# A change to a kernel

A Trainium2 kernel in Tile. Each change is traced through the code before it is run; then its result is given, and at the end why.

## The inputs

From the reference program:

~~~python
kernel_name = 'mk_flamingo_gated_d1_seqx_r4_439fe1'
~~~

The reference program's inputs, by name, type and shape:

~~~text
x: float32 [8, 256, 512]
ctx_2048: float32 [8, 256, 512]
g_xattn: float32 [1]
g_ffn: float32 [1]
L0_xattn_Wq: float32 [1024, 512]
L0_xattn_Wk: float32 [512, 128]
L0_xattn_Wv: float32 [512, 128]
L0_xattn_Wsk: float32 [512, 128]
L0_xattn_Wsv: float32 [512, 128]
L0_xattn_Wo: float32 [512, 512]
L0_ffn_w_router: float32 [512, 128]
L0_ffn_w_gate: float32 [512, 2048]
L0_ffn_w_up: float32 [512, 2048]
L0_ffn_w_down: float32 [256, 512]
L0_ffn_amplitudes: float32 [128, 8, 2]
L0_ffn_expert_scale: float32 [128]
L0_ffn_shared_w_gate: float32 [512, 512]
L0_ffn_shared_w_up: float32 [512, 512]
L0_ffn_shared_w_down: float32 [512, 512]
~~~

## The kernel

This version passes the check below. Lines that stand in the diff are not repeated here, as marked.

~~~python
from contextlib import ExitStack
import concourse.bass as bass
import concourse.tile as tile
from concourse import mybir
from concourse._compat import with_exitstack
from concourse.masks import make_identity
F32 = mybir.dt.float32
I32 = mybir.dt.int32
AF = mybir.ActivationFunctionType
ALU = mybir.AluOpType
AX = mybir.AxisListType
P = 128
B, T, HID = 8, 256, 512
NT = T // P
NC = HID // P
H, HK, D = 32, 8, 16
G = H // HK
NPAIR = HK // 2
Q = 32
NB = T // Q
NW = 3
WIN = 64
COLS = NW * 2 * Q
NK, I = 8, 256
NK2 = NK // 2
E, TOPK = 128, 4
SI = 512
NSI = SI // P
LN_EPS, EPS = 1e-5, 1e-8
MASKED = 1e32
@with_exitstack
def gated_block(
    ctx: ExitStack,
    tc: tile.TileContext,
    x: bass.AP,
    context_t: bass.AP,
    g_xattn: bass.AP,
    g_ffn: bass.AP,
    wq: bass.AP,
    wk: bass.AP,
    wv: bass.AP,
    wsk: bass.AP,
    wsv: bass.AP,
    wo: bass.AP,
    w_router: bass.AP,
    w_gate: bass.AP,
    w_up: bass.AP,
    w_down: bass.AP,
    amplitudes: bass.AP,
    expert_scale: bass.AP,
    sw_gate: bass.AP,
    sw_up: bass.AP,
    sw_down: bass.AP,
    out: bass.AP,
):
    nc = tc.nc
    const = ctx.enter_context(tc.tile_pool(name="const", bufs=1))
    one = ctx.enter_context(tc.tile_pool(name="one", bufs=1))
    two = ctx.enter_context(tc.tile_pool(name="two", bufs=2))
# ... lines 60 to 115 stand in the diff
    nc.vector.tensor_scalar(
        odd_i, rows_i, D, D.bit_length() - 1, op0=ALU.bitwise_and, op1=ALU.logical_shift_right
    )
    kmask = const.tile([P, 2], F32, tag="kmask", name="kmask")
    nc.vector.tensor_copy(kmask[:, 1:2], odd_i)
    nc.vector.tensor_scalar(
        kmask[:, 0:1], kmask[:, 1:2], -1.0, 1.0, op0=ALU.mult, op1=ALU.add
    )
    dist = const.tile([P, NW * Q], F32, tag="dist", name="dist")
    slope = const.tile([P, 1], F32, tag="slope", name="slope")
    for g in range(G):
        d = dist[g * Q : (g + 1) * Q, :]
        nc.gpsimd.iota(
            d, pattern=[[-1, NW * Q]], base=WIN, channel_multiplier=1,
            allow_small_or_imprecise_dtypes=True,
        )
        nc.gpsimd.affine_select(
            out=d, in_=d, compare_op=ALU.is_ge, fill=MASKED, base=WIN,
            pattern=[[-1, NW * Q]], channel_multiplier=1,
        )
        nc.gpsimd.affine_select(
            out=d, in_=d, compare_op=ALU.is_ge, fill=MASKED, base=-1,
            pattern=[[1, NW * Q]], channel_multiplier=-1,
        )
        nc.gpsimd.memset(slope[g * Q : (g + 1) * Q, :], 2.0 ** (-8.0 * g / H))
# ... lines 141 to 209 stand in the diff
                nc.tensor.matmul(
                    pk[:, s, :], lhsT=w_sb[:, c, :], rhs=src[:, c, :],
                    start=(c == 0), stop=(c == NC - 1),
                )
        for par in range(2):
            for s in range(2):
                nc.scalar.activation(
                    kT[:, par, :, s, :], pk[:, s, :].rearrange("p (b k) -> p b k", k=Q),
# ... lines 218 to 224 stand in the diff
                g = 2 * g2 + j
                for c in range(2 * NC):
                    nc.tensor.matmul(
                        pq[:, j, :], lhsT=wq_sb[:, c, g * P : (g + 1) * P],
# ... lines 229 to 272 stand in the diff
            pr = three.tile([P, NPAIR, COLS], F32, tag="pr", name=f"pr_{n}")
            nmax = small.tile([P, NPAIR], F32, tag="nmax", name=f"nm_{n}")
            den = small.tile([P, NPAIR], F32, tag="den", name=f"dn_{n}")
# ... lines 276 to 282 stand in the diff
                )
                nc.scalar.activation(
                    pr[:, p, lo:], pr[:, p, lo:], AF.Exp,
                    bias=nmax[:, p : p + 1], scale=-1.0, accum_out=den[:, p : p + 1],
                )
            probs[u], dens[u] = pr, den
        def divide(u):
            par, qb = u
            lo = first_col(qb)
            rden = small.tile([P, NPAIR], F32, tag="rden", name=f"rd_{b}_{par}_{qb}")
            nc.vector.reciprocal(rden, dens.pop(u))
            for p in range(NPAIR):
                nc.gpsimd.tensor_scalar(
                    probs[u][:, p, lo:], probs[u][:, p, lo:], rden[:, p : p + 1], 1.0,
                    op0=ALU.mult, op1=ALU.mult,
                )
# ... lines 299 to 458 stand in the diff
                gate = ps_gu.tile([P, 2 * I], F32, tag="gu", name=f"gu_{n}_0")
                up = None
                for name in ("wg", "wu"):
                    w_sb = wgu[name, i]
                    if name == "wu":
                        up = ps_gu.tile([P, 2 * I], F32, tag="gu", name=f"gu_{n}_1")
                    for c in range(NC):
                        nc.tensor.matmul(
                            gate if up is None else up, lhsT=hT[:, c, t * P : (t + 1) * P],
                            rhs=w_sb[:, c, :], start=(c == 0), stop=(c == NC - 1),
                        )
                    if name == "wg":
                        if late is not None:
                            late()
                            late = None
                        yield 3.5
                th = two.tile([P, 2 * I], F32, tag="th", name=f"th_{n}")
                nc.scalar.activation(th, gate, AF.Tanh, scale=0.5)
                nc.vector.scalar_tensor_tensor(
                    out=th, in0=th, scalar=1.0, in1=gate, op0=ALU.add, op1=ALU.mult
                )
                def late(t=t, k2=k2, th=th, up=up):
# ... lines 481 to 487 stand in the diff
                            nc.vector.scalar_tensor_tensor(
                                out=mixed[t], in0=part, scalar=cf, in1=mixed[t],
# ... lines 490 to 544 stand in the diff
    "L0_ffn_w_router", "L0_ffn_w_gate", "L0_ffn_w_up", "L0_ffn_w_down",
    "L0_ffn_amplitudes", "L0_ffn_expert_scale",
    "L0_ffn_shared_w_gate", "L0_ffn_shared_w_up", "L0_ffn_shared_w_down",
]
def kernel(**inputs):
    import numpy as np
    import concourse.bacc as bacc
    from concourse.bass_utils import run_bass_kernel_spmd
    nc = bacc.Bacc("TRN2", target_bir_lowering=False, num_devices=1)
    arrays, args = {}, []
    for name in _INS:
# ... lines 556 to 563 stand in the diff
        arrays[f"in_{name}"] = a
        args.append(
            nc.dram_tensor(f"in_{name}", a.shape, mybir.dt.from_np(a.dtype), kind="ExternalInput").ap()
        )
    args.append(nc.dram_tensor("out_0", (B, T, HID), F32, kind="ExternalOutput").ap())
    with tile.TileContext(nc) as tc:
        gated_block(tc, *args)
    r = run_bass_kernel_spmd(nc, [arrays], core_ids=[0])
    return r.results[0]["out_0"]
~~~

## The check

Each version is built for the chip and then run in the instruction-level simulator with its race detector on. The run must end, and the outputs must be finite and agree with the reference within bounds. A version can fail by a data race, a semaphore race, a deadlock, NaN or inf, wrong values, a read of memory that it has not written, or a refusal by the build. The simulator fills memory that was never written with NaN and refuses most reads of bytes that still belong to an earlier tile. Tile gives a tile its slot at its first write; tiles of one tag take their slots in the order in which the code first writes them, while other ready work may be reordered; a deadlock over slots is found when the kernel is built.

## Change 1, to the kernel above

~~~diff
--- before.py
+++ after.py
@@ -60,56 +60,60 @@
     three = ctx.enter_context(tc.tile_pool(name="three", bufs=3))
     small = ctx.enter_context(tc.tile_pool(name="small", bufs=4))
     PS = bass.MemoryType.PSUM
-    ps_gen = ctx.enter_context(tc.tile_pool(name="ps_gen", bufs=5, space=PS))
+    ps_gen = ctx.enter_context(tc.tile_pool(name="ps_gen", bufs=6, space=PS))
     ps_gu = ctx.enter_context(tc.tile_pool(name="ps_gu", bufs=2, space=PS))
-    ps_av = ctx.enter_context(tc.tile_pool(name="ps_av", bufs=1, space=PS))
+    loaded = {}
     def load(b):
         xt = three.tile([P, NT, HID], F32, tag="x", name=f"x_{b}")
-        ctT = two.tile([P, NC, T], F32, tag="aT", name=f"ctT_{b}", bufs=3)
+        ctT = one.tile([P, NC, T], F32, tag="ctT", name=f"ctT_{b}")
         nc.sync.dma_start(xt, x[b].rearrange("(t p) d -> p t d", p=P))
         nc.sync.dma_start(ctT, context_t[b].rearrange("(c p) t -> p c t", p=P))
-        return xt, ctT
-    loaded = {0: load(0)}
+        loaded[b] = xt, ctT
     def weight(src, rows, cols, name, eng):
         t = const.tile([P, rows // P, cols], F32, tag=name, name=name)
         eng.dma_start(t, src.rearrange("(c p) n -> p c n", p=P))
         return t
+    load(0)
     wsk_sb = weight(wsk, HID, HK * D, "wsk", nc.scalar)
     wk_sb = weight(wk, HID, HK * D, "wk", nc.scalar)
+    wq_sb = const.tile([P, 2 * NC, HID], F32, tag="wq", name="wq")
+    for half, eng in enumerate((nc.scalar, nc.sync)):
+        eng.dma_start(
+            wq_sb[:, half * NC : (half + 1) * NC, :],
+            wq[half * HID : (half + 1) * HID].rearrange("(c p) n -> p c n", p=P),
+        )
     wsv_sb = weight(wsv, HID, HK * D, "wsv", nc.scalar)
-    wv_sb = weight(wv, HID, HK * D, "wv", nc.scalar)
-    wq_sb = weight(wq, 2 * HID, HID, "wq", nc.scalar)
-    gates = const.tile([P, 2], F32, tag="gates", name="gates")
-    nc.sync.dma_start(gates[:, 0:1], g_xattn.partition_broadcast(P))
-    nc.sync.dma_start(gates[:, 1:2], g_ffn.partition_broadcast(P))
-    amp = const.tile([E, NK, 2], F32, tag="amp", name="amp")
-    nc.sync.dma_start(amp, amplitudes)
-    escale = const.tile([E, 1], F32, tag="escale", name="escale")
-    nc.sync.dma_start(escale, expert_scale.rearrange("(e o) -> e o", o=1))
-    wo_sb = const.tile([P, 2, 2, HID], F32, tag="wo", name="wo")
-    wo_v = wo.rearrange("(a e par r) n -> e par r a n", a=2, e=2, par=2)
-    for e in range(2):
-        for par in range(2):
-            nc.scalar.dma_start(wo_sb[e * 64 : (e + 1) * 64, par], wo_v[e, par])
-    wr_sb = weight(w_router, HID, E, "wr", nc.sync)
-    sg_sb = weight(sw_gate, HID, SI, "sg", nc.sync)
-    su_sb = weight(sw_up, HID, SI, "su", nc.sync)
-    wgu = {}
-    def load_gu(i):
-        k2 = i % NK2
-        for name, src in (("wg", w_gate), ("wu", w_up)):
-            t = two.tile([P, NC, 2 * I], F32, tag=name, name=f"{name}_{i}")
-            nc.sync.dma_start(
-                t, src.rearrange("(c p) n -> p c n", p=P)[:, :, k2 * 2 * I : (k2 + 1) * 2 * I]
-            )
-            wgu[name, i] = t
-    load_gu(0)
-    wd_sb = weight(w_down, I, HID, "wd", nc.sync)
-    sd_sb = weight(sw_down, SI, HID, "sd", nc.sync)
+    wv_sb = weight(wv, HID, HK * D, "wv", nc.sync)
     ident = const.tile([P, P], F32, tag="ident", name="ident")
     make_identity(nc, ident)
     neghalf = const.tile([P, NT], F32, tag="neghalf", name="neghalf")
     nc.gpsimd.memset(neghalf, -0.5)
+    def norm(xt, tiles, name):
+        n = len(tiles)
+        stats = small.tile([P, NT, 6], F32, tag="stats", name=f"st_{name}")
+        mv = small.tile([P, NT, 2], F32, tag="mv", name=f"mv_{name}")
+        for j, t in enumerate(tiles):
+            nc.vector.bn_stats(stats[:, j, :], xt[:, t, :])
+            nc.vector.bn_aggr(mv[:, j, :], stats[:, j, :])
+        veps = small.tile([P, NT], F32, tag="veps", name=f"ve_{name}")
+        nc.vector.tensor_scalar(veps[:, :n], mv[:, :n, 1], LN_EPS, None, op0=ALU.add)
+        rstd = small.tile([P, NT], F32, tag="rstd", name=f"rs_{name}")
+        nc.gpsimd.tensor_tensor(rstd[:, :n], veps[:, :n], neghalf[:, :n], ALU.pow)
+        xns = []
+        for j, t in enumerate(tiles):
+            xn = two.tile([P, HID], F32, tag="xn", name=f"xn_{name}_{t}")
+            nc.vector.tensor_scalar(
+                xn, xt[:, t, :], mv[:, j, 0:1], rstd[:, j : j + 1],
+                op0=ALU.subtract, op1=ALU.mult,
+            )
+            xns.append(xn)
+        return xns
+    def transposed(dst, src, t, name):
+        pt = ps_gen.tile([P, NC, P], F32, tag="gen", name=f"tr_{name}_{t}")
+        for c in range(NC):
+            nc.tensor.transpose(pt[:, c, :], src[:, c * P : (c + 1) * P], ident)
+        nc.scalar.copy(dst[:, :, t * P : (t + 1) * P], pt)
+    first_normed = norm(loaded[0][0], range(NT), "a0")
     rows_i = const.tile([P, 1], I32, tag="rows_i", name="rows_i")
     nc.gpsimd.iota(rows_i, pattern=[[0, 1]], base=0, channel_multiplier=1)
     odd_i = const.tile([P, 1], I32, tag="odd_i", name="odd_i")
@@ -141,69 +145,71 @@
     nbias = const.tile([P, HK, NW, 2, Q], F32, tag="nbias", name="nbias")
     for kv in range(HK):
         for s in range(2):
-            nc.vector.tensor_scalar(
+            nc.gpsimd.tensor_scalar(
                 nbias[:, kv, :, s, :], dist.rearrange("p (w k) -> p w k", k=Q),
                 slope, 2.0 ** (-8.0 * G * kv / H), op0=ALU.mult, op1=ALU.mult,
             )
-    vbd = const.tile([P, P // Q, NT * 2, NPAIR, G, D], F32, tag="vbd", name="vbd")
-    nc.gpsimd.memset(vbd.rearrange("p a b c g d -> p (a b c g d)"), 0.0)
+    vpad = const.tile([P, NT * 2, (2 * HK + 1) * D], F32, tag="vpad", name="vpad")
+    nc.gpsimd.memset(vpad.rearrange("p a n -> p (a n)"), 0.0)
+    vbd = const.tile([P, P // Q, NT * 2, HK, 2 * D], F32, tag="vbd", name="vbd")
+    gates = const.tile([P, 2], F32, tag="gates", name="gates")
     tg = const.tile([P, 2], F32, tag="tg", name="tg")
-    nc.scalar.activation(tg, gates, AF.Tanh)
-    psq = const.tile([E, NK, 2], F32, tag="psq", name="psq")
-    nc.vector.tensor_mul(psq, amp, amp)
+    wo_sb = const.tile([P, 2, 2, HID], F32, tag="wo", name="wo")
     mix = const.tile([E, NK], F32, tag="mix", name="mix")
-    nc.vector.tensor_add(mix, psq[:, :, 0], psq[:, :, 1])
-    msum = const.tile([E, 1], F32, tag="msum", name="msum")
-    nc.vector.tensor_reduce(msum, mix, AX.X, ALU.add)
-    nc.vector.tensor_scalar(msum, msum, EPS, None, op0=ALU.add)
-    mrec = const.tile([E, 1], F32, tag="mrec", name="mrec")
-    nc.vector.reciprocal(mrec, msum)
-    nc.vector.tensor_scalar(mix, mix, mrec, escale, op0=ALU.mult, op1=ALU.mult)
-    nc.vector.tensor_scalar(mix, mix, 0.5, None, op0=ALU.mult)
-    def norm(xt, name):
-        stats = small.tile([P, NT, 6], F32, tag="stats", name=f"st_{name}")
-        mv = small.tile([P, NT, 2], F32, tag="mv", name=f"mv_{name}")
-        for t in range(NT):
-            nc.vector.bn_stats(stats[:, t, :], xt[:, t, :])
-            nc.vector.bn_aggr(mv[:, t, :], stats[:, t, :])
-        veps = small.tile([P, NT], F32, tag="veps", name=f"ve_{name}")
-        nc.vector.tensor_scalar(veps, mv[:, :, 1], LN_EPS, None, op0=ALU.add)
-        rstd = small.tile([P, NT], F32, tag="rstd", name=f"rs_{name}")
-        nc.gpsimd.tensor_tensor(rstd, veps, neghalf, ALU.pow)
-        xns = []
-        for t in range(NT):
-            xn = two.tile([P, HID], F32, tag="xn", name=f"xn_{name}_{t}")
-            nc.vector.tensor_scalar(
-                xn, xt[:, t, :], mv[:, t, 0:1], rstd[:, t : t + 1],
-                op0=ALU.subtract, op1=ALU.mult,
+    later = {}
+    def other_weights():
+        nc.sync.dma_start(gates[:, 0:1], g_xattn.partition_broadcast(P))
+        nc.sync.dma_start(gates[:, 1:2], g_ffn.partition_broadcast(P))
+        wo_v = wo.rearrange("(c kg r) n -> c r kg n", c=4, kg=4)
+        for c in range(4):
+            nc.sync.dma_start(
+                wo_sb[c * 32 : (c + 1) * 32].rearrange("r kh gp n -> r (kh gp) n"), wo_v[c]
             )
-            xns.append(xn)
-        return xns
-    def transposed(dst, src, t, name):
-        pt = ps_gen.tile([P, NC, P], F32, tag="gen", name=f"tr_{name}_{t}")
-        for c in range(NC):
-            nc.tensor.transpose(pt[:, c, :], src[:, c * P : (c + 1) * P], ident)
-        nc.scalar.copy(dst[:, :, t * P : (t + 1) * P], pt)
-    normed = {}
-    def attention(b):
+        amp = const.tile([E, NK, 2], F32, tag="amp", name="amp")
+        nc.sync.dma_start(amp, amplitudes)
+        escale = const.tile([E, 1], F32, tag="escale", name="escale")
+        nc.sync.dma_start(escale, expert_scale.rearrange("(e o) -> e o", o=1))
+        later["wr"] = weight(w_router, HID, E, "wr", nc.sync)
+        load_gu(0)
+        load_gu(1)
+        later["wd"] = weight(w_down, I, HID, "wd", nc.sync)
+        later["sd"] = weight(sw_down, SI, HID, "sd", nc.sync)
+        return amp, escale
+    def coefficients(amp, escale):
+        nc.scalar.activation(tg, gates, AF.Tanh)
+        psq = const.tile([E, NK, 2], F32, tag="psq", name="psq")
+        nc.gpsimd.tensor_tensor(psq, amp, amp, ALU.mult)
+        nc.gpsimd.tensor_tensor(mix, psq[:, :, 0], psq[:, :, 1], ALU.add)
+        msum = const.tile([E, 1], F32, tag="msum", name="msum")
+        nc.vector.tensor_reduce(msum, mix, AX.X, ALU.add)
+        nc.vector.tensor_scalar(msum, msum, EPS, None, op0=ALU.add)
+        mrec = const.tile([E, 1], F32, tag="mrec", name="mrec")
+        nc.vector.reciprocal(mrec, msum)
+        nc.vector.tensor_scalar(mix, mix, mrec, escale, op0=ALU.mult, op1=ALU.mult)
+        nc.vector.tensor_scalar(mix, mix, 0.5, None, op0=ALU.mult)
+    wgu = {}
+    PIECES = NK2 + 1
+    def load_gu(i):
+        if i >= B * PIECES:
+            return
+        k2 = i % PIECES
+        for name, routed, shared in (("wg", w_gate, sw_gate), ("wu", w_up, sw_up)):
+            t = two.tile([P, NC, 2 * I], F32, tag=name, name=f"{name}_{i}")
+            src = routed[:, k2 * 2 * I : (k2 + 1) * 2 * I] if k2 < NK2 else shared
+            nc.sync.dma_start(t, src.rearrange("(c p) n -> p c n", p=P))
+            wgu[name, i] = t
+    projected = {}
+    def project(b):
+        if b > 0:
+            load(b)
         xt, ctT = loaded[b]
-        xns = normed.pop(b) if b in normed else norm(xt, f"a{b}")
-        xnT = two.tile([P, NC, T], F32, tag="aT", name=f"xnT_{b}", bufs=3)
+        xns = first_normed if b == 0 else norm(xt, range(NT), f"a{b}")
+        yield 1.0
+        xnT = two.tile([P, NC, T], F32, tag="xo", name=f"xnT_{b}")
         for t in range(NT):
             transposed(xnT, xns[t], t, f"x{b}")
-            yield 1.0
-        pv = ps_gen.tile([P, NT, 2, HK * D], F32, tag="gen", name=f"pv_{b}")
-        for t in range(NT):
-            for s, (w_sb, src) in enumerate(((wsv_sb, ctT), (wv_sb, xnT))):
-                for c in range(NC):
-                    nc.tensor.matmul(
-                        pv[:, t, s, :], lhsT=src[:, c, t * P : (t + 1) * P], rhs=w_sb[:, c, :],
-                        start=(c == 0), stop=(c == NC - 1),
-                    )
-        v_sb = one.tile([P, 2, NT * 2, NPAIR * D], F32, tag="v", name=f"v_{b}")
-        nc.scalar.copy(v_sb, pv.rearrange("p t s (e n) -> p e (t s) n", e=2))
-        yield 3.5
-        kT = one.tile([P, 2, NB, 2, Q], F32, tag="kT", name=f"kT_{b}")
+            yield 0.5
+        kT = two.tile([P, 2, NB, 2, Q], F32, tag="kT", name=f"kT_{b}")
         pk = ps_gen.tile([P, 2, T], F32, tag="gen", name=f"pk_{b}")
         for s, (w_sb, src) in enumerate(((wsk_sb, ctT), (wk_sb, xnT))):
             for c in range(NC):
@@ -218,7 +224,7 @@
                     AF.Copy, scale=kmask[:, par : par + 1],
                 )
         yield 3.5
-        qT = one.tile([P, NB, G, Q], F32, tag="qT", name=f"qT_{b}")
+        qT = two.tile([P, NB, G, Q], F32, tag="qT", name=f"qT_{b}")
         for g2 in range(G // 2):
             pq = ps_gen.tile([P, 2, T], F32, tag="gen", name=f"pq_{b}_{g2}")
             for j in range(2):
@@ -229,44 +235,68 @@
                         rhs=(ctT if c < NC else xnT)[:, c % NC, :],
                         start=(c == 0), stop=(c == 2 * NC - 1),
                     )
+                if j == 0:
+                    yield 3.5
             for j in range(2):
                 nc.vector.tensor_scalar(
                     qT[:, :, 2 * g2 + j, :], pq[:, j, :].rearrange("p (b q) -> p b q", q=Q),
                     -0.25, None, op0=ALU.mult,
                 )
-            yield 7.0
-        oT = two.tile([P, 2, 2, T], F32, tag="aT", name=f"oT_{b}", bufs=3)
-        if b + 1 < B:
-            loaded[b + 1] = load(b + 1)
-        pt = one.tile([P, NB, NPAIR, COLS], F32, tag="pt", name=f"pt_{b}")
-        units = [(par, qb) for par in range(2) for qb in range(NB)]
-        probs, dens, avs = {}, {}, {}
-        def spread(par):
-            for qd in range(P // Q):
-                for g in range(G):
-                    nc.sync.dma_start(
-                        vbd[g * Q : (g + 1) * Q, qd, :, :, g].rearrange("p u c d -> p (u c) d"),
-                        v_sb[qd * Q : (qd + 1) * Q, par].rearrange("p u (c d) -> p (u c) d", d=D),
+            yield 3.5
+        pv = ps_gen.tile([P, NT, 2, HK * D], F32, tag="gen", name=f"pv_{b}")
+        for t in range(NT):
+            for s, (w_sb, src) in enumerate(((wsv_sb, ctT), (wv_sb, xnT))):
+                for c in range(NC):
+                    nc.tensor.matmul(
+                        pv[:, t, s, :], lhsT=src[:, c, t * P : (t + 1) * P], rhs=w_sb[:, c, :],
+                        start=(c == 0), stop=(c == NC - 1),
                     )
+        nc.scalar.copy(
+            vpad[:, :, D:].rearrange("p a (k r) -> p a k r", r=2 * D)[:, :, :, :D],
+            pv.rearrange("p t s (k d) -> p (t s) k d", d=D),
+        )
+        projected[b] = kT, qT
+        yield 3.5
+    QT = NB // NT
+    def attention(b):
+        xt, _ = loaded[b]
+        kT, qT = projected.pop(b)
+        pt = one.tile([P, QT, 2, NPAIR, COLS], F32, tag="pt", name=f"pt_{b}")
+        oT = two.tile([P, 2, 2, T], F32, tag="xo", name=f"oT_{b}")
+        units = [
+            (par, qb)
+            for t in range(NT)
+            for par in range(2)
+            for qb in range(t * QT, (t + 1) * QT)
+        ]
+        probs, dens = {}, {}
+        for qd in range(P // Q):
+            for g in range(G):
+                at = D * (1 - g % 2)
+                nc.sync.dma_start(
+                    vbd[g * Q : (g + 1) * Q, qd].rearrange("p a k r -> p a (k r)"),
+                    vpad[qd * Q : (qd + 1) * Q, :, at : at + 2 * HK * D],
+                )
         def first_col(qb):
             return max(0, NW - 1 - qb) * 2 * Q
-        def score(u):
-            par, qb = u
-            first = max(0, qb - NW + 1)
-            lo = first_col(qb)
-            n = f"{b}_{par}_{qb}"
-            scs = []
-            for p in range(NPAIR):
-                rows = slice(32 * p, 32 * (p + 1))
-                sc = ps_gen.tile([P, COLS], F32, tag="gen", name=f"sc_{n}_{p}")
-                nc.tensor.matmul(
-                    sc[:, lo:], lhsT=qT[rows, qb].rearrange("p g q -> p (g q)"),
-                    rhs=kT[rows, par, first : qb + 1].rearrange("p b s k -> p (b s k)"),
-                    start=True, stop=True,
-                )
-                scs.append(sc)
+        def score(us):
+            n = f"{b}_{us[0][0]}_{us[0][1]}"
+            scs = [
+                ps_gen.tile([P, 2, COLS], F32, tag="gen", name=f"sc_{n}_{p}")
+                for p in range(NPAIR)
+            ]
+            for j, (par, qb) in enumerate(us):
+                first = max(0, qb - NW + 1)
+                for p in range(NPAIR):
+                    rows = slice(32 * p, 32 * (p + 1))
+                    nc.tensor.matmul(
+                        scs[p][:, j, first_col(qb) :],
+                        lhsT=qT[rows, qb].rearrange("p g q -> p (g q)"),
+                        rhs=kT[rows, par, first : qb + 1].rearrange("p b s k -> p (b s k)"),
+                        start=True, stop=True,
+                    )
             return scs
-        def soften(u, scs):
+        def soften(u, scs, j):
             par, qb = u
             lo = first_col(qb)
             n = f"{b}_{par}_{qb}"
@@ -276,7 +306,7 @@
             for p in range(NPAIR):
                 kv = 2 * p + par
                 nc.vector.tensor_tensor_reduce(
-                    out=pr[:, p, lo:], in0=scs[p][:, lo:],
+                    out=pr[:, p, lo:], in0=scs[p][:, j, lo:],
                     in1=nbias[:, kv].rearrange("p w s k -> p (w s k)")[:, lo:],
                     scale=1.0, scalar=3.0e38, op0=ALU.add, op1=ALU.min,
                     accum_out=nmax[:, p : p + 1],
@@ -299,160 +329,137 @@
         def turn(u):
             par, qb = u
             lo = first_col(qb)
-            nc.vector.transpose(pt[:, qb, :, lo:], probs.pop(u)[:, :, lo:])
-        def values(u):
-            par, qb = u
-            if qb < NW - 1:
-                return
-            if qb == NW - 1:
-                avs[par] = ps_av.tile([P, 2, T], F32, tag="av", name=f"av_{b}_{par}")
-            av = avs[par]
-            blocks = [qb - NW + 1] if qb < NB - 1 else range(NB - NW, NB)
-            for kb in blocks:
-                nq = min(NW, NB - kb)
+            nc.vector.transpose(pt[:, qb % QT, par, :, lo:], probs.pop(u)[:, :, lo:])
+        def values(t):
+            avs = [
+                ps_gen.tile([P, 2, P], F32, tag="gen", name=f"av_{b}_{t}_{gp}")
+                for gp in range(2)
+            ]
+            q0, q1 = t * QT, (t + 1) * QT
+            kbs = range(max(0, q0 - NW + 1), q1)
+            for kb in kbs:
+                lo, hi = max(kb, q0), min(kb + NW, q1)
                 for s in range(2):
-                    for p in range(NPAIR):
-                        e, a = p % 2, p // 2
-                        rhs = pt[:, kb : kb + nq, p, :].rearrange(
-                            "p b (w s q) -> p b w s q", w=NW, s=2
-                        )
-                        at = rhs[:, 0, NW - 1, s, :]
-                        moving = bass.AP(
-                            tensor=at.tensor, offset=at.offset,
-                            ap=[list(at.ap[0]), [NPAIR * COLS - 2 * Q, nq], [1, Q]],
-                        )
-                        nc.tensor.matmul(
-                            av[64 * e : 64 * (e + 1), a, kb * Q : (kb + nq) * Q],
-                            lhsT=vbd[:, kb % (P // Q), kb // (P // Q) * 2 + s, p].rearrange(
-                                "p g d -> p (g d)"
-                            ),
-                            rhs=moving,
-                            start=(kb == 0 and s == 0 and a == 0),
-                            stop=(kb == NB - 1 and s == 1 and a == 1),
-                            skip_group_check=True,
-                        )
-            if qb == NB - 1:
-                nc.scalar.copy(oT[:, par], av)
-        spread(0)
+                    for kh in range(2):
+                        for c in range(4):
+                            kv = 2 * c + kh
+                            for gp in range(2):
+                                rows = slice(64 * gp, 64 * (gp + 1))
+                                at = pt[
+                                    rows, lo - q0, kh, c,
+                                    ((NW - 1 - lo + kb) * 2 + s) * Q :
+                                    ((NW - 1 - lo + kb) * 2 + s + 1) * Q,
+                                ]
+                                moving = bass.AP(
+                                    tensor=at.tensor, offset=at.offset,
+                                    ap=[
+                                        list(at.ap[0]),
+                                        [2 * NPAIR * COLS - 2 * Q, hi - lo], [1, Q],
+                                    ],
+                                )
+                                nc.tensor.matmul(
+                                    avs[gp][
+                                        32 * c : 32 * (c + 1), kh,
+                                        (lo - q0) * Q : (hi - q0) * Q,
+                                    ],
+                                    lhsT=vbd[
+                                        rows, kb % (P // Q), kb // (P // Q) * 2 + s, kv, :
+                                    ],
+                                    rhs=moving,
+                                    start=(kb == kbs[0] and s == 0 and kh == 0),
+                                    stop=(kb == kbs[-1] and s == 1 and kh == 1),
+                                    skip_group_check=True,
+                                )
+            for gp in range(2):
+                nc.scalar.copy(oT[:, gp, :, t * P : (t + 1) * P], avs[gp])
         n = len(units)
-        for i in range(n + 3):
-            scs = score(units[i]) if i < n else None
-            if 0 <= i - 3 < n:
-                values(units[i - 3])
-            if i - 3 == NB - 1:
-                spread(1)
-            if 0 <= i - 1 < n:
+        scs = None
+        for i in range(n + 2):
+            if i < n and i % 2 == 0:
+                scs = score(units[i : i + 2])
+            if i == n // 2 + 2:
+                values(0)
+                start(tail(b, 0, oT), 0.12)
+            if 1 <= i <= n:
                 divide(units[i - 1])
-            if 0 <= i - 2 < n:
+            if i >= 2:
                 turn(units[i - 2])
-            if scs is not None:
-                soften(units[i], scs)
-            if i == n and b + 1 < B:
-                normed[b + 1] = norm(loaded[b + 1][0], f"a{b + 1}")
-            yield 5.0
-        for t in range(NT):
-            po = ps_gen.tile([P, HID], F32, tag="gen", name=f"po_{b}_{t}")
-            for ch in range(2 * 2):
-                nc.tensor.matmul(
-                    po, lhsT=oT[:, ch // 2, ch % 2, t * P : (t + 1) * P],
-                    rhs=wo_sb[:, ch // 2, ch % 2, :],
-                    start=(ch == 0), stop=(ch == 3),
-                )
-            nc.vector.scalar_tensor_tensor(
-                out=xt[:, t, :], in0=po, scalar=tg[:, 0:1], in1=xt[:, t, :],
-                op0=ALU.mult, op1=ALU.add,
+            if i < n:
+                soften(units[i], scs, i % 2)
+            yield 1.0
+        values(1)
+        start(tail(b, 1, oT), 0.08)
+        yield 0.5
+    hTs, coef = {}, {}
+    def tail(b, t, oT):
+        n = f"{b}_{t}"
+        xt, _ = loaded[b]
+        yield 0.5
+        po = ps_gen.tile([P, HID], F32, tag="gen", name=f"po_{n}")
+        for ch in range(4):
+            nc.tensor.matmul(
+                po, lhsT=oT[:, ch // 2, ch % 2, t * P : (t + 1) * P],
+                rhs=wo_sb[:, ch % 2, ch // 2, :], start=(ch == 0), stop=(ch == 3),
             )
-            yield 3.5
+        nc.vector.scalar_tensor_tensor(
+            out=xt[:, t, :], in0=po, scalar=tg[:, 0:1], in1=xt[:, t, :],
+            op0=ALU.mult, op1=ALU.add,
+        )
+        (xn,) = norm(xt, [t], f"f{b}")
+        yield 2.0
+        if t == 0:
+            hTs[b] = two.tile([P, NC, T], F32, tag="hT", name=f"hT_{b}")
+        hT = hTs[b]
+        transposed(hT, xn, t, f"f{b}")
+        yield 1.0
+        pl = ps_gen.tile([P, E], F32, tag="gen", name=f"pl_{n}")
+        for c in range(NC):
+            nc.tensor.matmul(
+                pl, lhsT=hT[:, c, t * P : (t + 1) * P], rhs=later["wr"][:, c, :],
+                start=(c == 0), stop=(c == NC - 1),
+            )
+        nmax = small.tile([P, 1], F32, tag="rnm", name=f"rnm_{n}")
+        nc.vector.tensor_reduce(nmax, pl, AX.X, ALU.max, negate=True)
+        prob = two.tile([P, E + 4], F32, tag="prob", name=f"prob_{n}")
+        nc.gpsimd.memset(prob[:, E:], -1.0)
+        den = small.tile([P, 1], F32, tag="rdn", name=f"rdn_{n}")
+        nc.scalar.activation(prob[:, :E], pl, AF.Exp, bias=nmax, scale=1.0, accum_out=den)
+        yield 1.0
+        rden = small.tile([P, 1], F32, tag="rrd", name=f"rrd_{n}")
+        nc.vector.reciprocal(rden, den)
+        nc.vector.tensor_scalar(prob[:, :E], prob[:, :E], rden, None, op0=ALU.mult)
+        top = small.tile([P, 8], F32, tag="top", name=f"top_{n}")
+        nc.vector.max(out=top, in_=prob[:, :E])
+        tsum = small.tile([P, 1], F32, tag="tsum", name=f"tsum_{n}")
+        nc.vector.tensor_reduce(tsum, top[:, :TOPK], AX.X, ALU.add)
+        nc.vector.memset(top[:, TOPK:], -1.0)
+        rest = two.tile([P, E + 4], F32, tag="rest", name=f"rest_{n}")
+        nc.vector.match_replace(out=rest, in_to_replace=top, in_values=prob, imm_value=0.0)
+        sel = rest[:, :E]
+        nc.vector.tensor_sub(sel, prob[:, :E], sel)
+        nc.vector.tensor_scalar(tsum, tsum, EPS, None, op0=ALU.add)
+        rts = small.tile([P, 1], F32, tag="rts", name=f"rts_{n}")
+        nc.vector.reciprocal(rts, tsum)
+        yield 2.0
+        pst = ps_gen.tile([P, P], F32, tag="gen", name=f"pst_{n}")
+        nc.tensor.transpose(pst, sel, ident)
+        selT = one.tile([P, P], F32, tag="selT", name=f"selT_{n}")
+        nc.scalar.copy(selT, pst)
+        yield 1.0
+        pc = ps_gen.tile([P, NK], F32, tag="gen", name=f"pc_{n}")
+        nc.tensor.matmul(pc, lhsT=selT, rhs=mix, start=True, stop=True)
+        cf = small.tile([P, NK], F32, tag="cf", name=f"cf_{n}")
+        nc.vector.tensor_scalar(cf, pc, rts, None, op0=ALU.mult)
+        coef[b, t] = cf
+        yield 0.0
     def feed_forward(b):
+        hT = hTs[b]
         xt, _ = loaded.pop(b)
-        xns = norm(xt, f"f{b}")
-        yield 1.0
-        hT = one.tile([P, NC, T], F32, tag="hT", name=f"hT_{b}")
-        for t in range(NT):
-            transposed(hT, xns[t], t, f"f{b}")
-            yield 0.5
-        routed = []
-        for t in range(NT):
-            n = f"{b}_{t}"
-            pl = ps_gen.tile([P, E], F32, tag="gen", name=f"pl_{n}")
-            for c in range(NC):
-                nc.tensor.matmul(
-                    pl, lhsT=hT[:, c, t * P : (t + 1) * P], rhs=wr_sb[:, c, :],
-                    start=(c == 0), stop=(c == NC - 1),
-                )
-            nmax = small.tile([P, 1], F32, tag="rnm", name=f"rnm_{n}")
-            nc.vector.tensor_reduce(nmax, pl, AX.X, ALU.max, negate=True)
-            prob = two.tile([P, E + 4], F32, tag="prob", name=f"prob_{n}")
-            nc.gpsimd.memset(prob[:, E:], -1.0)
-            den = small.tile([P, 1], F32, tag="rdn", name=f"rdn_{n}")
-            nc.scalar.activation(prob[:, :E], pl, AF.Exp, bias=nmax, scale=1.0, accum_out=den)
-            routed.append((prob, den))
-            yield 0.9
-        def pick(t):
-            prob, den = routed[t]
-            n = f"{b}_{t}"
-            rden = small.tile([P, 1], F32, tag="rrd", name=f"rrd_{n}")
-            nc.vector.reciprocal(rden, den)
-            nc.vector.tensor_scalar(prob[:, :E], prob[:, :E], rden, None, op0=ALU.mult)
-            top = small.tile([P, 8], F32, tag="top", name=f"top_{n}")
-            nc.vector.max(out=top, in_=prob[:, :E])
-            tsum = small.tile([P, 1], F32, tag="tsum", name=f"tsum_{n}")
-            nc.vector.tensor_reduce(tsum, top[:, :TOPK], AX.X, ALU.add)
-            nc.vector.memset(top[:, TOPK:], -1.0)
-            rest = two.tile([P, E + 4], F32, tag="rest", name=f"rest_{n}")
-            nc.vector.match_replace(out=rest, in_to_replace=top, in_values=prob, imm_value=0.0)
-            sel = rest[:, :E]
-            nc.vector.tensor_sub(sel, prob[:, :E], sel)
-            nc.vector.tensor_scalar(tsum, tsum, EPS, None, op0=ALU.add)
-            rts = small.tile([P, 1], F32, tag="rts", name=f"rts_{n}")
-            nc.vector.reciprocal(rts, tsum)
-            return sel, rts
-        coef = []
-        def mixture(t, sel, rts):
-            n = f"{b}_{t}"
-            pst = ps_gen.tile([P, P], F32, tag="gen", name=f"pst_{n}")
-            nc.tensor.transpose(pst, sel, ident)
-            selT = one.tile([P, P], F32, tag="selT", name=f"selT_{n}")
-            nc.scalar.copy(selT, pst)
-            yield 0.2
-            pc = ps_gen.tile([P, NK], F32, tag="gen", name=f"pc_{n}")
-            nc.tensor.matmul(pc, lhsT=selT, rhs=mix, start=True, stop=True)
-            cf = small.tile([P, NK], F32, tag="cf", name=f"cf_{n}")
-            nc.vector.tensor_scalar(cf, pc, rts, None, op0=ALU.mult)
-            coef.append(cf)
-        shT = one.tile([P, NSI, T], F32, tag="shT", name=f"shT_{b}")
-        picked = []
         late = None
-        for ic in range(NSI):
-            pg = ps_gu.tile([P, 2, T], F32, tag="gu", name=f"ps_{b}_{ic}")
-            for j, w_sb in enumerate((sg_sb, su_sb)):
-                for c in range(NC):
-                    nc.tensor.matmul(
-                        pg[:, j, :], lhsT=w_sb[:, c, ic * P : (ic + 1) * P], rhs=hT[:, c, :],
-                        start=(c == 0), stop=(c == NC - 1),
-                    )
-            if ic < NT:
-                picked.append(pick(ic))
-            if late is not None:
-                late()
-            def late(ic=ic, pg=pg):
-                th = two.tile([P, 2 * I], F32, tag="th", name=f"sth_{b}_{ic}")
-                nc.scalar.activation(th[:, :T], pg[:, 0, :], AF.Tanh, scale=0.5)
-                nc.vector.scalar_tensor_tensor(
-                    out=th[:, :T], in0=th[:, :T], scalar=1.0, in1=pg[:, 0, :],
-                    op0=ALU.add, op1=ALU.mult,
-                )
-                nc.vector.scalar_tensor_tensor(
-                    out=shT[:, ic, :], in0=th[:, :T], scalar=0.5, in1=pg[:, 1, :],
-                    op0=ALU.mult, op1=ALU.mult,
-                )
-            yield 3.5
-        for t in range(NT):
-            yield from mixture(t, *picked[t])
         mixed = [one.tile([P, I], F32, tag=f"mixed{t}", name=f"mixed_{b}_{t}") for t in range(NT)]
         for k2 in range(NK2):
-            i = b * NK2 + k2
-            if i + 1 < B * NK2:
+            i = b * PIECES + k2
+            if k2 > 0:
                 load_gu(i + 1)
             for t in range(NT):
                 n = f"{b}_{t}_{k2}"
@@ -481,7 +488,7 @@
                     nc.vector.tensor_mul(th, th, up)
                     for j in range(2):
                         k = 2 * k2 + j
-                        part, cf = th[:, j * I : (j + 1) * I], coef[t][:, k : k + 1]
+                        part, cf = th[:, j * I : (j + 1) * I], coef[b, t][:, k : k + 1]
                         if k == 0:
                             nc.vector.tensor_scalar(mixed[t], part, cf, None, op0=ALU.mult)
                         else:
@@ -490,55 +497,90 @@
                                 op0=ALU.mult, op1=ALU.add,
                             )
                 yield 3.5
-        for name in ("wg", "wu"):
-            for k2 in range(NK2):
-                wgu.pop((name, b * NK2 + k2))
+        i = b * PIECES + NK2
+        load_gu(i + 1)
+        shT = one.tile([P, NSI, T], F32, tag="shT", name=f"shT_{b}")
+        mTs = []
+        for ic in range(NSI):
+            pg = ps_gu.tile([P, 2, T], F32, tag="gu", name=f"ps_{b}_{ic}")
+            for j, name in enumerate(("wg", "wu")):
+                for c in range(NC):
+                    nc.tensor.matmul(
+                        pg[:, j, :], lhsT=wgu[name, i][:, c, ic * P : (ic + 1) * P],
+                        rhs=hT[:, c, :], start=(c == 0), stop=(c == NC - 1),
+                    )
+            late()
+            def late(ic=ic, pg=pg):
+                th = two.tile([P, 2 * I], F32, tag="th", name=f"sth_{b}_{ic}")
+                nc.scalar.activation(th[:, :T], pg[:, 0, :], AF.Tanh, scale=0.5)
+                nc.vector.scalar_tensor_tensor(
+                    out=th[:, :T], in0=th[:, :T], scalar=1.0, in1=pg[:, 0, :],
+                    op0=ALU.add, op1=ALU.mult,
+                )
+                nc.vector.scalar_tensor_tensor(
+                    out=shT[:, ic, :], in0=th[:, :T], scalar=0.5, in1=pg[:, 1, :],
+                    op0=ALU.mult, op1=ALU.mult,
+                )
+            yield 3.5
+            if ic >= NSI - NT:
+                t = ic - (NSI - NT)
+                pm = ps_gen.tile([P, 2, P], F32, tag="gen", name=f"pm_{b}_{t}")
+                for j in range(2):
+                    nc.tensor.transpose(pm[:, j, :], mixed[t][:, j * P : (j + 1) * P], ident)
+                mT = one.tile([P, 2, P], F32, tag=f"mT{t}", name=f"mT_{b}_{t}")
+                nc.scalar.copy(mT, pm)
+                mTs.append(mT)
+        late()
+        load_gu(i + 2)
         for t in range(NT):
             n = f"{b}_{t}"
             po = ps_gen.tile([P, HID], F32, tag="gen", name=f"pd_{n}")
+            for j in range(2):
+                nc.tensor.matmul(
+                    po, lhsT=mTs[t][:, j, :], rhs=later["wd"][:, j, :],
+                    start=(j == 0), stop=False,
+                )
             for ic in range(NSI):
                 nc.tensor.matmul(
-                    po, lhsT=shT[:, ic, t * P : (t + 1) * P], rhs=sd_sb[:, ic, :],
-                    start=(ic == 0), stop=False,
-                )
-            if late is not None:
-                late()
-                late = None
-            pm = ps_gen.tile([P, 2, P], F32, tag="gen", name=f"pm_{n}")
-            for i in range(2):
-                nc.tensor.transpose(pm[:, i, :], mixed[t][:, i * P : (i + 1) * P], ident)
-            mT = one.tile([P, 2, P], F32, tag="mT", name=f"mT_{n}")
-            nc.scalar.copy(mT, pm)
-            yield 4.0
-            for i in range(2):
-                nc.tensor.matmul(
-                    po, lhsT=mT[:, i, :], rhs=wd_sb[:, i, :], start=False, stop=(i == 1)
+                    po, lhsT=shT[:, ic, t * P : (t + 1) * P], rhs=later["sd"][:, ic, :],
+                    start=False, stop=(ic == NSI - 1),
                 )
             nc.vector.scalar_tensor_tensor(
                 out=xt[:, t, :], in0=po, scalar=tg[:, 1:2], in1=xt[:, t, :],
                 op0=ALU.mult, op1=ALU.add,
             )
             nc.sync.dma_start(out[b, t * P : (t + 1) * P, :], xt[:, t, :])
-            yield 1.0
-    STEPS_A, STEPS_F = 127.0, 96.0
-    if True:
-        for b in range(B + 1):
-            att = attention(b) if b < B else None
-            ff = feed_forward(b - 1) if b > 0 else None
-            done_a = done_f = 0.0
-            while att is not None or ff is not None:
-                if att is not None and (ff is None or done_a / STEPS_A <= done_f / STEPS_F):
-                    w = next(att, None)
-                    if w is None:
-                        att = None
-                    else:
-                        done_a += w
-                else:
-                    w = next(ff, None)
-                    if w is None:
-                        ff = None
-                    else:
-                        done_f += w
+            yield 5.0
+    active = []
+    now = [0.0]
+    def start(gen, length, at=None, total=None):
+        active.append([now[0] if at is None else at, len(active), gen, length, total or 8.0])
+    def run(until):
+        while active:
+            item = min(active, key=lambda a: a[0])
+            if item[0] >= until:
+                return
+            now[0] = item[0]
+            cost = next(item[2], None)
+            if cost is None:
+                active.remove(item)
+            else:
+                item[0] += cost / item[4] * item[3]
+    start(project(0), 0.05, at=-2.0, total=20.0)
+    run(-1.9)
+    coef_in = other_weights()
+    start(attention(0), 1.0, at=-1.2, total=18.5)
+    start(project(1), 0.6, at=-1.19, total=20.0)
+    run(-0.9)
+    coefficients(*coef_in)
+    for b in range(B):
+        run(float(b))
+        start(feed_forward(b), 1.0, at=float(b), total=80.0)
+        if b + 1 < B:
+            start(attention(b + 1), 0.93, at=b + 0.01, total=18.5)
+        if b + 2 < B:
+            start(project(b + 2), 0.33, at=b + 0.1, total=20.0)
+    run(float(B + 1))
 _INS = [
     "x", "ctx_2048", "g_xattn", "g_ffn",
     "L0_xattn_Wq", "L0_xattn_Wk", "L0_xattn_Wv", "L0_xattn_Wsk", "L0_xattn_Wsv", "L0_xattn_Wo",
@@ -556,8 +598,6 @@
         a = np.asarray(inputs[name])
         if name == "L0_xattn_Wq":
             a = a.reshape(-1, HK, G, D).transpose(0, 2, 1, 3).reshape(a.shape)
-        if name in ("L0_xattn_Wv", "L0_xattn_Wsv"):
-            a = a.reshape(-1, NPAIR, 2, D).transpose(0, 2, 1, 3).reshape(a.shape)
         if name == "ctx_2048":
             a = a.transpose(0, 2, 1)
         a = np.ascontiguousarray(a)
~~~

### Trace

1. Hunks in order.
- Pools: `ps_gen` 5 to 6 banks, `ps_av` gone; `ctT` moves to a one-slot tag; `load` fills `loaded`; `wq` is loaded in two halves; `sg`/`su` become a fifth `wg`/`wu` piece.
- `norm(xt, tiles, name)` and `transposed` move up; `first_normed` is made early.
- `nbias` and `psq` move to GpSimd; `vpad` is new; `vbd` is reshaped; late weights move to `other_weights`, arithmetic to `coefficients`.
- `project` is split from `attention`; `kT`, `qT` and `hT` get two slots; tag `xo` holds `xnT` and `oT`.
- `score` handles two units; `values(t)` works per token tile; `tail` holds output projection and router.
- Feed-forward: five pieces, shared piece last, down projection reordered.
- Driver: `start`/`run` by time. The host permutation of Wv/Wsv is dropped.

2. PSUM. 6 + 2 = 8 banks. The largest new tile, `[P, 2, COLS]` with COLS = 3*2*32 = 192, is 384 fp32 = 1536 B, inside a bank.

3. SBUF, large tiles in bytes.
- Before: const 86912, one 46592, two 55424 (aT 12288, wg+wu 32768, xn 4096, th 4096, prob+rest 2176), three 21504; 210432.
- After: const 74880 (`sg`, `su` -16384, `vpad` +4352); one 37376 (ctT 4096, pt 24576, selT 512, mixed 2048, shT 4096, mT 2048); two 75904 (wg+wu 32768, xn 4096, xo, kT, qT and hT 8192 each, th 4096, prob+rest 2176); three 21504; 209664.
- The small tags are the same. The total falls by 768 B from a layout that was built, so space closes.

4. V layout. `vpad` rows are 17*16 = 272 wide and zeroed whole. The copy fills `[D:]` seen as 8 x 32, first 16 of each. For even g, `at = 16`, so slot kv is [V, 0], ending at 272. For odd g, `at = 0`, so it is [0, V], ending at 256. The 16 DMAs over qd and g write every byte of `vbd`, so its missing memset matters nowhere. Natural head order kv = 2p + par matches `nbias[:, kv]` and kT rows 32p, so dropping the host permutation agrees.

5. `values`. DVE transposes 32x32 blocks, so pt rows are (g, k), columns (w, s, q).
- t=0: kbs 0..3. kb=0 gives lo 0, hi 3, w = 2; kb=1 gives lo 1, hi 4; kb=3 gives lo 3, hi 4.
- t=1: q0=4, kbs 2..7. kb=2 gives lo 4, hi 5, w = 0; kb=3 has w = 1 at query block 4 and 0 at 5; kb=7 gives lo 7, hi 8.
- The step `2 * NPAIR * COLS - 2 * Q` = 1536 - 64 moves one query block on and one w back, matching `pt [P, QT, 2, NPAIR, COLS]`.
- Does it read unwritten columns for qb 0 or 1? Query block 0 reads only w=2, column 128 on, and `first_col(0)` is 128. Query block 1 reads w = 1 and 2 from column 64. All written.

6. Written bits. `start` holds for first kb, s=0, kh=0, for each c and gp. Each c is one 32-partition quadrant, each gp its own bank. The Trainium skill's PSUM page says first_mm clears the bank in the quadrants written. Then kh=1 finds clear bits and overwrites; kb=1 overwrites block 3 and adds to blocks 1 and 2. No later start clears a partial sum. The two row tiles (rows 0-63, 64-127) write different banks, as that page demands; different column tiles may share one. Starts 0/32/64/96 are legal tile positions by the TensorE page. In `score` both halves of a bank use start, but neither accumulates and data survives a bit clear.

7. Output projection. Partition 32c + 16*(g%2) + d, kh, gp is feature c*128 + kh*64 + gp*32 + 16*(g%2) + d. `"(c kg r) n -> c r kg n"` gives kg = 2*kh + gp, stored `[kh, gp]`. The tail pairs `oT[:, ch // 2, ch % 2]` (gp, kh) with `wo_sb[:, ch % 2, ch // 2]`. These agree.

8. Driver. Could one-copy `vpad`/`vbd` be overwritten in code order before use?
- `project` costs 1+1+3.5+14+3.5 = 23; it writes `vpad` after 19.5.
- project(0): write at -1.951, end -1.9425, before `run(-1.9)` returns. attention(0) spreads at -1.2. project(1) writes at -1.19 + 0.585 = -0.605.
- Steady state: attention(b+1) spreads at b+0.01; project(b+2) writes at b+0.42; attention(b+2) spreads at b+1.01.
- `vbd` is last read by `values(1)` at b+0.915, before the next spread.
Each write falls between the right readers, and Tile orders the accesses.

9. Tails. attention(0) reaches `i == n // 2 + 2` (10) at -0.659, after `coefficients` at -0.9, so `tg` and `mix` are written first. Turns 0..7 precede `values(0)`, turn 8 follows it, so the halved `pt` is not overwritten early in code. The tail costs 7.5 of 8: tail(0,1) sets `coef` at -0.152; later tail(b+1,1) does at about b+0.990. Both precede the feed-forward that reads it and pops `loaded`.

10. Slots of `gen`. `scs` hold 4 across a yield; `pq` holds one from `if j == 0: yield 3.5`; other tiles are used up within a step. 4+1+1 = 6. At `values(0)` there are 4 scs + 2 avs = 6; is a `pq` open too, making 7? project(1) holds pq at -1.025 to -0.92 and -0.815 to -0.71; values(0) is at -0.659. Later, project(b+2) ends at b+0.48 and values(0) comes at b+0.513. Six suffice.

11. Other slots.
- `xo`: xnT_0, xnT_1, oT_0 (xnT_0 is dead), then xnT_2, oT_1; never three live.
- `xn`: project reads both by b+0.125, tails come after b+0.51.
- `x`: three live batches; x_{b+3} loads at b+1.1, feed_forward(b) ended its work at b+0.94.
- `cf`: two per batch, four slots, two batches. `hT`: two batches.
- `kT`/`qT` of b+2 replace those of b, whose attention is over.
No cycle of slots.

12. Weight pieces. 0 and 1 are preloaded; k2=1 loads piece 2; k2=3 loads the shared piece; then `load_gu(i + 1)` takes piece 3's slot and `load_gu(i + 2)`, after the last shared matmul, the shared one's. The last trips stop at 40. Two slots always hold what is read. `gu`: a pending `up` or `pg` plus one new tile; `late()` frees the former before the next. `mixed` is complete at `late()` of ic=0; its transposes begin at ic=2. Feed-forward costs 56+14+10 = 80, matching `total=80.0`.

13. Legality. GpSimd's new operands are all SBUF. VectorE takes one PSUM input per instruction. `norm` with one tile writes and reads only column 0. Its small tiles repeat a name across t (`st_f0`); tags govern slots, and no printed line makes a repeated name an error, a small remaining risk.

14. Weighing. No fault was found. The riskiest access is the single `vpad`/`vbd` pair under interleaved batches, closed by `start(attention(b + 1), 0.93, at=b + 0.01, total=18.5)` preceding `start(project(b + 2), 0.33, at=b + 0.1, total=20.0)`. Next is the exact fit of six `gen` banks, closed by step 10. The forecast is a pass.

Verdict before the run: it passes the check (chance of passing: 87 in 100).

### Result

The version passed the check. It also gave the right result on a Trainium2 chip.

## Why change 1 passed

A near version read memory that it had not written, or went out of bounds:

~~~text
RuntimeError: Attempt to read data for sbuf tensor tg_174 (id: 30) accessed memory that's uninitialized
~~~

From that version to this one:

~~~diff
--- before.py
+++ after.py
@@ -572,5 +572,5 @@
     start(attention(0), 1.0, at=-1.2, total=18.5)
     start(project(1), 0.6, at=-1.19, total=20.0)
-    run(-0.6)
+    run(-0.9)
     coefficients(*coef_in)
     for b in range(B):
~~~

The gated residual in `tail` reads `tg[:, 0:1]`, and the only write of `tg` stands in `coefficients`. Tile takes dependencies from the order in which code is traced, and the simulator's message shows the rule for a scalar operand such as `tg[:, 0:1]`: a read of bytes never written is refused. So `coefficients(*coef_in)` must be traced before any tail reaches its second step.

The clock in `run` decides this. `attention(0)` starts at -1.2 and moves 1/18.5 per unit of cost, so `if i == n // 2 + 2` (n = 16, i = 10) is met at about -0.659. There `start(tail(b, 0, oT), 0.12)` begins. After `yield 0.5`, which is 0.0075 of clock, the step with `scalar=tg[:, 0:1]` is traced at about -0.652.

With `run(-0.6)` that step falls inside the run, before `coefficients`, and the message names `tg`: "accessed memory that's uninitialized". With `run(-0.9)` the clock stops 0.248 before that step, the coefficients are traced, and only then does the tail run. `mix` is read later in the same tail, at about -0.547, so even the near version traced its write first. The times follow from the code; the message names the tensor, not the reading instruction.

The trace in hindsight. The forecast was right. Step 9 decided it: it put `i == n // 2 + 2` at -0.659, after `coefficients` at -0.9, "so `tg` and `mix` are written first". The near version lost that order for `tg`. Step 14 ranked `vpad`/`vbd` and the six `gen` banks above this margin, although this is the one that a run shows breaking. Recounted: SBUF 210432 to 209664 B, the `vpad` writes at -0.605 and b+0.42, the tail cost of 7.5 and the feed-forward cost of 80 all agree with the code. The pass settles the repeated-name doubt of step 13: `st_f0` was accepted by the build. It also shows that no slot deadlock was found with six `gen` slots.

To carry over. When generators are interleaved by a clock and shared constants are computed between two `run` calls, work out the clock time of the first step that reads each constant and check that the preceding `run` stops before it.
